# A change to a kernel

A Trainium2 kernel in Tile. Each change is traced through the code before it is run; then its result is given, and at the end why.

## The inputs

The reference program's inputs, by name, type and shape:

~~~text
x: float32 [8, 512, 256]
ctx_768: float32 [8, 64, 192]
mask_BxS2_bk0: bool [8, 64]
mask_BxS_bf1: bool [8, 512]
mask_BxS2_bf1: bool [8, 64]
L0_xattn_W_q: float32 [256, 512]
L0_xattn_W_k: float32 [192, 512]
L0_xattn_W_v: float32 [192, 512]
L0_xattn_W_o: float32 [512, 256]
L0_xattn_b_o: float32 [256]
L0_ffn_expert_sel: float32 [16, 256]
L0_ffn_keys: float32 [16, 256, 64]
L0_ffn_values: float32 [16, 64, 256]
L0_ffn_route_scale: float32 [1]
L1_xattn_Wq: float32 [256, 128]
L1_xattn_Wk: float32 [192, 128]
L1_xattn_Wv: float32 [192, 256]
L1_xattn_W_film_in: float32 [256, 512]
L1_xattn_b_film_in: float32 [512]
L1_xattn_W_film_out: float32 [256, 512]
L1_xattn_b_film_out: float32 [512]
L1_xattn_g_norm_in: float32 [256]
L1_xattn_b_norm_in: float32 [256]
L1_xattn_g_norm_out: float32 [256]
L1_xattn_b_norm_out: float32 [256]
L1_xattn_g_ffn: float32 [256]
L1_xattn_b_ffn: float32 [256]
L1_xattn_W1: float32 [256, 1024]
L1_xattn_b1: float32 [1024]
L1_xattn_W2: float32 [1024, 256]
L1_xattn_b2: float32 [256]
L1_xattn_log_dt: float32 [256]
L1_xattn_A_re: float32 [256, 64]
L1_xattn_A_im: float32 [256, 64]
L1_xattn_C_re: float32 [256, 64]
L1_xattn_C_im: float32 [256, 64]
L1_xattn_D_skip: float32 [256]
L1_xattn_mod_gate: float32 []
L1_ffn_gate_w: float32 [8, 256]
L1_ffn_ln_gamma: float32 [256]
L1_ffn_ln_beta: float32 [256]
L1_ffn_fc1s: float32 [8, 1024, 256]
L1_ffn_b1s: float32 [8, 1024]
L1_ffn_fc2s: float32 [8, 256, 1024]
L1_ffn_b2s: float32 [8, 256]
~~~

## The kernel

This version passes the check below. Parts that the changes do not touch are left out, as marked.

~~~python
import math
from types import SimpleNamespace
from contextlib import ExitStack
import concourse.bass as bass
import concourse.tile as tile
from concourse import mybir
from concourse._compat import with_exitstack
from concourse.masks import make_identity
F32 = mybir.dt.float32
I32 = mybir.dt.int32
U8 = mybir.dt.uint8
F16 = mybir.dt.float16
# ... lines 13 to 15 left out
AX = mybir.AxisListType
PSUM = bass.MemoryType.PSUM
DRAM = bass.MemoryType.DRAM
P = 128
B, S, D = 8, 512, 256
NT = B * S
TPB = S // P
NTILE = NT // P
SC, DC = 64, 192
H0, H1 = 8, 4
NE0, NE1 = 16, 8
FF = 1024
NF = FF // P
# ... lines 29 to 31 left out
CAP = NT // NE1
NQ = CAP // P
ROW = D + NE1
# ... lines 35 to 39 left out
IN_TIME = (0, 1, 3, 2)
SEARCH_ROUNDS = 13
BUILD_STEPS = 159
ROUND = 12582912.0
INV2PI = 1.0 / (2.0 * math.pi)
PI_A = 6.28125
PI_B = 2.0 * math.pi - PI_A
SIN_MAX = 3.1415925
LN2_A = 0.693359375
LN2_B = math.log(2.0) - LN2_A
@with_exitstack
def xattn_ffn_two_layers(ctx: ExitStack, tc: tile.TileContext, a: dict, out: bass.AP):
    nc = tc.nc
# ... lines 53 to 67 stand in the diff
        t = p.tile(shape, dtype, name=name)
        (eng or nc.sync).dma_start(t, src)
        return t
    def spread_row(p, name, src, eng=None):
        return load(p, name, src.partition_broadcast(P), [P, src.shape[0]], F32, eng)
    def bcast(ap, shape):
        return ap.to_broadcast(shape)
    def tiles(b):
        return slice(b * TPB, (b + 1) * TPB)
    xr = a["x"].rearrange("(t p) d -> p t d", p=P)
    outr = out.rearrange("(t p) d -> p t d", p=P)
    mid_x = dram.tile([NT, D], F32, name="mid_x")
    midr = mid_x.rearrange("(t p) d -> p t d", p=P)
    tab = dram.tile([NT, ROW], F32, name="tab")
    tabr = tab.rearrange("(t p) d -> p t d", p=P)
    ident = const.tile([P, P], F32, name="ident")
    make_identity(nc, ident)
    ident_h = const.tile([P, P], BF16, name="ident_h")
    nc.vector.tensor_copy(ident_h, ident)
    mhalf = const.tile([P, 1], F32, name="mhalf")
    nc.gpsimd.memset(mhalf, -0.5)
    Kf = const.tile([P, 12, D], F32, name="Kf")
    scores = const.tile([P, NTILE, NE1], F32, name="scores")
    def key_bias(p, src, name):
        m8 = p.tile([P, B * SC], U8, name=name + "_u8")
        nc.scalar.dma_start(m8, src.partition_broadcast(P))
        mb = p.tile([P, B * SC], F32, name=name)
        nc.vector.tensor_scalar(mb, m8, 1.0, FMAX, ALU.subtract, ALU.mult)
        return mb
    def inv_sqrt(dst, var):
# ... lines 98 to 107 stand in the diff
            nc.vector.bn_stats(st, src)
            nc.vector.bn_aggr(self.mv[:, t, :], st)
# ... lines 110 to 118 stand in the diff
                nc.gpsimd.tensor_tensor(r2, r2, self.mv[:, sl, 1], ALU.mult)
                inv_sqrt(r2, r2)
        def apply(self, dst, src, t):
# ... lines 122 to 146 stand in the diff
            due += [(t0 + (t1 - t0) * (k + 0.5) / n, i) for k in range(n)]
        for _, i in sorted(due):
            next(parts[i][0], None)
        for p in parts:
            assert next(p[0], "done") == "done", p
    def two_layers(first, rhs):
        acc = [ps_o() for _ in range(TPB // 2)]
        for f in range(NF):
            h = first(f)
            yield
# ... lines 157 to 162 left out
                    stop=(f == NF - 1 and j % 2 == 1),
                )
            yield
        return [v.rearrange("p (i d) -> p i d", i=2) for v in acc]
    eb = pool(ctx, "early_b")
    kblk = eb.tile([P, B, H1, SC], F32, name="kblk")
    nc.gpsimd.memset(kblk, 0.0)
    V1T = eb.tile([P, 2, B * SC], F32, name="V1T")
    sr, sl = ExitStack(), ExitStack()
    fw = pool(sr, "f0_c", side="right")
# ... lines 173 to 182 stand in the diff
    with ExitStack() as s0:
        wp = pool(s0, "a0_w")
        ctxT = load(wp, "ctxT", a["ctxT"].rearrange("(c p) s -> p c s", c=2), [96, 2, B * SC], eng=nc.scalar)
        wk = load(wp, "wk", a["Wk0"].rearrange("(c p) n -> p c n", c=2), [96, 2, 512], eng=nc.scalar)
        wqT = load(wp, "wqT", a["WqT0"].rearrange("(c p) n -> p c n", p=P), [P, 4, D], eng=nc.scalar)
        wv = load(wp, "wv", a["Wv0"].rearrange("(c p) n -> p c n", c=2), [96, 2, 512])
# ... lines 189 to 195 stand in the diff
        keys = load(fw, "keys", a["keys"].rearrange("(k p) n -> p k n", p=P), [P, 2, FF])
        vals = load(fw, "vals", a["vals"].rearrange("(c p) n -> p c n", p=P), [P, NF, D])
        selT = load(fw, "selT", a["selT"].rearrange("(k p) n -> p k n", p=P), [P, 2, NE0])
# ... lines 199 to 204 stand in the diff
                mm(ps, [(w[:, c, m * P : (m + 1) * P], ctxT[:, c, :]) for c in range(2)])
                nc.scalar.copy(dst[:, m, :], ps)
        for h in range(H0):
            r0 = 64 * (h % 2)
            for dq in range(2):
                ps = ps_m()
                mm(ps, [(wqT[r0 : r0 + 64, h // 2, dq * P : (dq + 1) * P], kT[r0 : r0 + 64, h // 2, :])])
                nc.vector.tensor_copy(M0[:, dq, :, h, :], ps.rearrange("p (b j) -> p b j", b=B))
        for b in range(B):
            for hp in range(2):
                ps = ps_m()
                for g in range(2):
                    for r0 in (0, 64):
                        c = 2 * hp + g
                        mm(
                            ps[r0 : r0 + 64, g * D : (g + 1) * D],
                            [(vT[r0 : r0 + 64, c, b * SC : (b + 1) * SC], wo[r0 : r0 + 64, c, :])],
                        )
                nc.vector.tensor_copy(VO[:, b, 2 * hp : 2 * hp + 2, :], ps.rearrange("p (g d) -> p g d", g=2))
        ps = ps_m()
        mm(ps, [(wk1[:, c, :], ctxT[:, c, :]) for c in range(2)])
        for h in range(H1):
            r = slice(32 * h, 32 * h + 32)
            nc.scalar.copy(kblk[r, :, h, :], ps[r].rearrange("p (b j) -> p b j", b=B))
        for m in range(2):
# ... lines 230 to 235 stand in the diff
        nc.gpsimd.iota(sp_i, [[1, NE0], [0, 64]], base=3 * NE0, channel_multiplier=-1)
        nc.vector.tensor_scalar(sp_i, sp_i, NE0 - 1, None, ALU.bitwise_and)
        nc.vector.tensor_scalar(spread.rearrange("p f n -> p (f n)"), sp_i, 0.0, None, ALU.is_equal)
    def conv_kernel(stack):
        kg = pool(stack, "kg")
        shp = [P, D]
        dskip = kg.tile([1, D], F32, name="dskip")
        Kt = kg.tile([P, TPB, D], F32, name="Kt")
        jv = kg.tile([P, 32], F32, name="jv")
        hv = kg.tile([P, 16], F32, name="hv")
# ... lines 246 to 256 left out
        def reduced(k, w):
            ts(k, w, INV2PI, ROUND, ALU.mult, ALU.add)
            yield
            ts(k, k, ROUND, None, ALU.subtract)
# ... lines 261 to 266 left out
        def params():
# ... lines 268 to 270 left out
            nc.gpsimd.memset(ph[0:64], math.pi / 2)
# ... lines 272 to 274 left out
            kts.append(pool(stack, "kt"))
        def params_in(kp):
# ... lines 277 to 283 left out
            ts(k, ldt, 1.0 / math.log(2.0), ROUND, ALU.mult, ALU.add)
            ts(k, k, ROUND, None, ALU.subtract)
# ... lines 286 to 300 left out
            nc.scalar.activation(em1, av, AF.Tanh, scale=0.5)
# ... lines 302 to 319 left out
            tt(er, er, q, ALU.subtract)
# ... lines 321 to 325 left out
            tt(nr, nr, t1, ALU.subtract)
# ... lines 327 to 343 left out
            tt(dci, dci, t1, ALU.subtract)
# ... lines 345 to 351 left out
        def u_part(c):
# ... lines 353 to 355 left out
            dsl = slice(d0, d0 + n)
            def per_d(v):
                return bcast(v[:, dsl].unsqueeze(2), shape)
            hb = bcast(hv.unsqueeze(1), shape)
# ... lines 360 to 383 left out
        def v_part(c):
# ... lines 385 to 387 left out
            dsl = slice(d0, d0 + n)
            def per_d(v):
                return bcast(v[:, dsl].unsqueeze(2), shape)
            jb = bcast(jv.unsqueeze(1), shape)
# ... lines 392 to 405 left out
            ps = ps_m()
            for d in range(n):
                mm(ps[0:32, d * 16 : (d + 1) * 16], [(e[:, d, :], U[:, (d0 + d) % (D // 2), :])])
# ... lines 409 to 411 left out
        def transform():
            FW = []
            for j, name in enumerate(("k_e", "k_w", "k_c", "k_k")):
                FW.append(kts[0].tile([P, 1024], F32, name=name))
                nc.sync.dma_start(FW[-1], a["FW"].rearrange("(j p) k -> p j k", p=P)[:, j, :])
            tt(Kt[0:1, 0, :], Kt[0:1, 0, :], dskip, ALU.add)
            for f in range(8):
                ps = ps_m()
                mm(ps[:, :D], [(FW[j][:, f * P : (f + 1) * P], Kt[:, j, :]) for j in range(TPB)])
                nc.scalar.copy(Kf[:, f, :], ps[:, :D])
                yield
            nc.vector.tensor_copy(Kf[:, 8:12, :], Kf[:, 0:4, :])
            nc.vector.tensor_copy(Kf[0:1, 8, :], Kf[0:1, 4, :])
            nc.vector.memset(Kf[0:1, 4, :], 0.0)
        yield from params()
        for half in range(2):
            for c in (2 * half, 2 * half + 1):
                yield from u_part(c)
            for c in range(4 * half, 4 * half + 4):
                yield from v_part(c)
# ... lines 432 to 455 stand in the diff
            sc = a0t.tile([P, H0, SC], F32, name="sc", bufs=4)
# ... lines 457 to 463 stand in the diff
            )
            mx = small.tile([P, H0], F32, name="mx0")
            nc.vector.tensor_reduce(mx, sc, AX.X, ALU.max)
            nc.vector.tensor_tensor(sc, sc, bcast(mx.unsqueeze(2), [P, H0, SC]), ALU.subtract)
            nc.scalar.activation(sc, sc, AF.Exp)
            sm = small.tile([P, H0], F32, name="sm0")
            nc.vector.tensor_reduce(sm, sc, AX.X, ALU.add)
            nc.vector.reciprocal(sm, sm)
# ... lines 472 to 484 stand in the diff
        scs = {}
        for j in range(TPB + 2):
            if j < TPB:
                scs[j] = weights(j)
                yield
            if j > 1:
                values(j - 2, scs.pop(j - 2))
                yield
        n_f0.close(b)
# ... lines 494 to 515 stand in the diff
        wrk = f0t.tile([P, TPB, NP], F32, name="wrk")
        for j in range(TPB):
            nc.vector.max(m8[:, j, :], lg[:, j, :])
        nc.vector.memset(m8[:, :, KTOP0:8], PAD)
        for j in range(TPB):
            nc.vector.match_replace(wrk[:, j, :], m8[:, j, :], lg[:, j, :], 2.0 * PAD)
        sel = f0t.tile([P, TPB, NE0], F32, name="sel")
        nc.vector.tensor_tensor(sel, wrk[:, :, 0:NE0], lg[:, :, 0:NE0], ALU.not_equal)
        nc.vector.tensor_tensor(w, w, sel, ALU.mult)
        sm = small.tile([P, TPB], F32, name="sm1")
# ... lines 526 to 554 stand in the diff
            nc.vector.tensor_tensor(h, h, wB, ALU.mult)
            return h
        for i, acc in enumerate((yield from two_layers(first, vals))):
            pair = xb[:, 2 * i : 2 * i + 2, :]
            nc.vector.tensor_tensor(pair, acc, pair, ALU.add)
            for j in (2 * i, 2 * i + 1):
                n_a1.rows(xb[:, j, :], b * TPB + j)
        n_a1.close(b)
        nc.sync.dma_start(midr[:, tiles(b), :], xb)
    build = conv_kernel(sl)
# ... lines 565 to 570 stand in the diff
        sl.close()
        ns.xb_p = pool(sx, "xb", 4)
# ... lines 573 to 578 stand in the diff
        ns.tm = a1c.tile([P, NTILE], F32, name="tm")
        nc.vector.tensor_scalar(ns.tm, tm8, 1.0 / H1, None, ALU.mult)
        with ExitStack() as st:
            tmp = pool(st, "a1_w")
            gb = [spread_row(tmp, n, a[n]) for n in ("g_in", "b_in")]
            ns.films = {
                "in": film_weights(tmp, "W_fi", "b_fi", "Fin", gb),
                "out": film_weights(tmp, "W_fo", "b_fo", "Fout"),
            }
        ns.FX = load(a1c, "FX", a["FX"].rearrange("(j p) k -> p j k", p=P), [P, 2, 1024])
        ns.a1t = pool(s2l, "a1_t", 2)
        ns.cvt = pool(s2l, "cv_t", 2)
    def dense():
        sr.close()
        late = pool(s2r, "late", side="right")
        ns.IW = load(late, "IW", a["IW"].rearrange("(f p) t -> p f t", p=P), [P, 8, 2 * P])
        ns.w1 = load(late, "w1", a["W1"].rearrange("(k p) n -> p k n", p=P), [P, 2, FF])
        ns.w2 = load(late, "w2", a["W2"].rearrange("(c p) n -> p c n", p=P), [P, NF, D])
        ns.gff = load(late, "gff", a["g_ffn"], [P, 2])
        ns.bff = load(late, "bff", a["b_ffn"], [P, 2])
        ns.b1 = load(late, "b1", a["b1"], [P, NF])
        ns.b2 = spread_row(late, "b2", a["b2"])
# ... lines 601 to 606 stand in the diff
        w = load(ns.a1c, name + "_w", a[wname].rearrange("(k p) n -> p k n", p=P), [P, 2, 2 * D])
        brow = ns.a1c.tile([65, 2 * D], F32, name=name + "_b")
        nc.sync.dma_start(brow[64:65, :], a[bname].rearrange("(o d) -> o d", o=1))
        nc.vector.tensor_scalar(brow[64:65, :], brow[64:65, :], ns.gate[64:65, :], None, ALU.mult)
        nc.vector.tensor_scalar(brow[64:65, :D], brow[64:65, :D], 1.0, None, ALU.add)
        nc.vector.tensor_scalar(w, w, ns.gate, None, ALU.mult)
        if gb is not None:
            for rows, v in ((slice(0, P), w), (slice(64, 65), brow[64:65].unsqueeze(1))):
                n = rows.stop - rows.start
                s, h = v[:, :, :D], v[:, :, D:]
                g, b_ = (bcast(t[rows].unsqueeze(1), [n, v.shape[1], D]) for t in gb)
                t = tmp.tile([P, 2, D], F32, name=name + "_t")[rows, : v.shape[1]]
                nc.vector.tensor_tensor(t, s, b_, ALU.mult)
                nc.vector.tensor_tensor(h, h, t, ALU.add)
                nc.vector.tensor_tensor(s, s, g, ALU.mult)
# ... lines 622 to 628 stand in the diff
        nc.gpsimd.tensor_copy(F[64:65, :], brow[64:65, :])
        return F
    xbs, xis, ams = {}, {}, {}
    def attend1(b):
# ... lines 633 to 643 stand in the diff
        yield
# ... lines 645 to 651 stand in the diff
            )
            sc = ns.a1t.tile([P, H1, SC], F32, name="sc1", bufs=5)
# ... lines 654 to 660 stand in the diff
            )
            scs.append(sc)
        yield
        for j in range(TPB):
            t = b * TPB + j
            sc = scs[j]
            wrk = ns.a1t.tile([P, H1, SC], F32, name="wrk1", bufs=3)
            top = ns.a1t.tile([P, H1, KTOP1], F32, name="top", bufs=3)
            sm = small.tile([P, H1], F32, name="sm2")
            nmx = small.tile([P, H1], F32, name="nmx")
# ... lines 671 to 679 left out
            nc.vector.tensor_tensor(wrk, wrk, sc, ALU.not_equal)
            for h in range(H1):
                nc.scalar.activation(
                    top[:, h, :], top[:, h, :], AF.Exp, bias=nmx[:, h : h + 1], accum_out=sm[:, h : h + 1]
                )
                nc.scalar.activation(sc[:, h, :], sc[:, h, :], AF.Exp, bias=nmx[:, h : h + 1])
            nc.vector.reciprocal(sm, sm)
            nc.vector.tensor_scalar(sm, sm, ns.tm[:, t : t + 1], None, ALU.mult)
            nc.gpsimd.tensor_tensor(wrk, wrk, bcast(sm.unsqueeze(2), [P, H1, SC]), ALU.mult)
            nc.gpsimd.tensor_tensor(sc, sc, wrk, ALU.mult)
# ... lines 690 to 696 stand in the diff
        nc.scalar.copy(amT[0:SC, :], pa[0:SC, :])
# ... lines 698 to 706 stand in the diff
    KfX = Kf[:, 4:12, :].rearrange("p (c f) d -> p f c d", c=2)
    def convolve(b):
        xb, xi, amT = xbs[b], xis[b], ams.pop(b)
        Fout = film("out", b)
        fold = [ns.cvt.tile([P, 2, D], F32, name="fold%d" % i, bufs=1) for i in range(2)]
        nc.vector.tensor_tensor(fold[0], xi[:, 0:2, :], xi[:, 2:4, :], ALU.add)
        nc.gpsimd.tensor_tensor(fold[1], xi[:, 0:2, :], xi[:, 2:4, :], ALU.subtract)
# ... lines 714 to 720 stand in the diff
                    [
                        (ns.FX[:, h, (4 * c + f) * P : (4 * c + f + 1) * P], fold[(c + f // 2) % 2][:, h, :])
                        for h in range(2)
                    ],
                )
            xf = ps.rearrange("p (c d) -> p c d", c=2)
            for o, (kk, op) in enumerate(((Kf8, ALU.subtract), (KfX, ALU.add))):
                t = ns.cvt.tile([P, 2, D], F32, name="t%d" % o)
                nc.vector.tensor_tensor(t, xf, kk[:, f], ALU.mult)
                y = ns.cvt.tile([P, D], F32, name="yf", bufs=10)
                nc.gpsimd.tensor_tensor(y, t[:, 0, :], t[:, 1, :], op)
# ... lines 732 to 738 stand in the diff
            even = ns.cvt.tile([P, D], F32, name="even")
            nc.scalar.copy(even, ps[:, :D])
            for j, op in ((h, ALU.add), (h + 2, ALU.subtract)):
                t = b * TPB + j
                yv = ns.cvt.tile([P, D], F32, name="yv")
# ... lines 744 to 750 stand in the diff
                nc.gpsimd.tensor_tensor(xi[:, j, :], yv, u, ALU.add)
                n_f1.rows(xi[:, j, :], t)
                yield
# ... lines 754 to 770 stand in the diff
            return g
        for i, acc in enumerate((yield from two_layers(first, ns.w2))):
            pair = xi[:, 2 * i : 2 * i + 2, :]
            nc.vector.tensor_tensor(pair, acc, pair, ALU.add)
            for j in (2 * i, 2 * i + 1):
                n_out.rows(xi[:, j, :], b * TPB + j)
        n_out.close(b)
    def settle(b):
        xb, xi = xbs[b], xis[b]
        for j in range(TPB):
            t = b * TPB + j
            r = ns.zt_p.tile([P, D], F32, name="r_out", bufs=2)
            n_out.apply(r, xi[:, j, :], t)
            nc.gpsimd.tensor_tensor(r, r, ns.gout, ALU.mult)
            nc.gpsimd.tensor_tensor(r, r, ns.bout, ALU.add)
            nc.vector.tensor_tensor(xb[:, j, :], xb[:, j, :], r, ALU.add)
            n_z.rows(xb[:, j, :], t)
            yield
        n_z.close(b)
# ... lines 790 to 814 stand in the diff
        for i, j in enumerate(IN_TIME[2:]):
            nc.gpsimd.tensor_copy(zt[:, j, D:], scores[:, b * TPB + 2 + i, :])
        nc.sync.dma_start(tabr[:, sl, :], zt)
    def once(action):
        action()
        yield
    T2 = 8.0
# ... lines 822 to 833 stand in the diff
        parts += [
            (attend1(b), 20, t + 0.05, t + 1),
            (convolve(b), 12, t + 1.2, t + 2.2),
            (dense1(b), 18, t + 2.25, t + 3.25),
            (settle(b), 5, t + 3.3, t + 3.45),
            (offer(b), 2, t + 3.7, t + 3.9),
        ]
    parts.append((once(s2l.close), 1, T2 + B + 1.25, T2 + B + 1.25))
    emit(parts)
    s2r.close()
    sx.close()
    last = pool(ctx, "last")
    gam = load(last, "gam", a["gamma"], [P, 2])
    bet = load(last, "bet", a["beta"], [P, 2])
    bb1 = load(last, "bb1", a["b1s"], [P, NE1 * NF])
    bb2 = last.tile([P, NE1, D], F32, name="bb2")
# ... lines 850 to 852 left out
    tok = last.tile([P, NTILE], F32, name="tok")
    tok4 = tok.rearrange("p (b i) -> p b i", i=TPB)
    for i, j in enumerate(IN_TIME):
        nc.gpsimd.iota(
            tok4[:, :, i],
            [[S, B]],
# ... lines 859 to 876 left out
    nc.vector.tensor_scalar(same_i, same_i, NE1 - 1, None, ALU.bitwise_and)
# ... lines 878 to 881 left out
    step = last.tile([P, SEARCH_ROUNDS, 3], F32, name="step")
    for r in range(SEARCH_ROUNDS):
        nc.vector.tensor_scalar(step[:, r, :], third, 2.0 ** (-1 - 2 * r), None, ALU.mult)
    wpool = pool(ctx, "fc_w", 2)
    def fc_weights(e):
        f1 = wpool.tile([P, 2, FF], F32, name="fc1")
        nc.sync.dma_start(f1, a["fc1T"][e].rearrange("(k p) n -> p k n", p=P))
        f2 = wpool.tile([P, NF, D], F32, name="fc2")
        nc.sync.dma_start(f2, a["fc2T"][e].rearrange("(c p) n -> p c n", p=P))
        return f1, f2
# ... lines 892 to 898 stand in the diff
    thr = last.tile([P, 1], F32, name="thr")
    nc.vector.memset(thr, 0.0)
    for r in range(SEARCH_ROUNDS):
        cand = small.tile([P, 3], F32, name="cand")
        nc.vector.tensor_scalar(cand, step[:, r, :], thr, None, ALU.add)
        cnt = small.tile([P, 3], F32, name="cnt")
        for i in range(3):
            ge = small.tile([P, 2 * P], F16, name="ge")
            nc.vector.tensor_scalar(
                ge, sT, cand[:, i : i + 1], None, ALU.is_ge, ALU.add, accum_out=cnt[:, i : i + 1]
            )
        cnt_h = small.tile([P, 3], F16, name="cnt_h")
        nc.vector.tensor_copy(cnt_h, cnt)
        pso = ps_o()
        mm(pso[:, :3], [(same, cnt_h)])
        ok = small.tile([P, 3], F32, name="ok")
        taken = small.tile([P, 1], F32, name="taken")
        nc.vector.tensor_scalar(ok, pso[:, :3], CAP - 0.5, None, ALU.is_ge, ALU.add, accum_out=taken)
# ... lines 917 to 923 stand in the diff
    slot = last.tile(shp, F16, name="slot")
    tokq = last.tile([P, NE1, NTILE, NQ], F16, name="tokq")
    with ExitStack() as s7:
        sp = pool(s7, "sel_p")
        cat = sp.tile([P, 2, NE1, NTILE], F16, name="cat")
        tb = sp.tile([P, NE1], F32, name="tb")
        nc.vector.tensor_copy(tb, pst[:, :NE1])
        tbb = bcast(tb.unsqueeze(2), shp)
        nc.vector.tensor_tensor(cat[:, 0], by_e, tbb, ALU.is_gt)
        nc.vector.tensor_tensor(cat[:, 1], by_e, tbb, ALU.is_equal)
        catf = cat.rearrange("p g e t -> p (g e t)")
        total = ps_m()
        mm(total, [(ones_h, catf)])
        within = ps_m()
        cat4 = catf.rearrange("p (n i) -> p n i", i=TPB)
        within4 = within.rearrange("p (n i) -> p n i", i=TPB)
        mm(within4[:, :, 0:2], [(behind, cat4[:, :, 0:2])])
        mm(within4[:, :, 2:4], [(behind_m, cat4[:, :, 2:4])])
        seg = sp.tile([P, 2 * NE1, NTILE], F32, name="seg")
        nc.gpsimd.memset(seg, 1.0)
        nc.gpsimd.memset(seg[:, :, 0:1], 0.0)
        run = sp.tile([P, 2, NE1, NTILE], F32, name="run")
# ... lines 946 to 949 left out
        pos2 = sp.tile([P, 2, NE1, NTILE], F32, name="pos2")
        pos2f = pos2.rearrange("p g e t -> p (g e t)")
        nc.vector.tensor_tensor(pos2f, runf, within, ALU.add)
        nc.vector.tensor_tensor(
            pos2[:, 1], pos2[:, 1], bcast(run[:, 0, :, NTILE - 1 : NTILE], shp), ALU.add
        )
        nc.vector.scalar_tensor_tensor(pos2f, pos2f, OUT_OF_LIST, catf, ALU.subtract, ALU.mult)
        pos = sp.tile(shp, I32, name="pos")
        nc.vector.scalar_tensor_tensor(pos, pos2[:, 0], OUT_OF_LIST, pos2[:, 1], ALU.add, ALU.add)
        part = sp.tile([P, 2, NE1, NTILE], I32, name="part")
# ... lines 960 to 962 left out
        tkb = bcast(tok.unsqueeze(1), shp)
# ... lines 964 to 967 left out
    wk2 = pool(ctx, "x_t", 2)
    yp = pool(ctx, "x_y", 3 * NQ)
    def listed(e):
        hot = wk2.tile([P, NTILE, P], F16, name="hot")
        nc.vector.tensor_tensor(
            hot,
            bcast(iota_a.unsqueeze(1), [P, NTILE, P]),
            bcast(slot[:, e, :].unsqueeze(2), [P, NTILE, P]),
# ... lines 976 to 978 left out
        mm(pso[:, :NQ], [(hot[:, t, :], tokq[:, e, t, :]) for t in range(NTILE)])
        idx = wk2.tile([P, NQ], I32, name="idx", bufs=3)
        nc.vector.tensor_scalar(idx, pso[:, :NQ], TOK_SHIFT, None, ALU.add)
        ys = []
        for q in range(NQ):
# ... lines 984 to 987 left out
                in_=tab[:, :],
                in_offset=bass.IndirectOffsetOnAxis(ap=idx[:, q : q + 1], axis=0),
            )
            ys.append(y)
        return idx, ys
    lists = {0: listed(0)}
    for e in range(NE1):
        f1, f2 = fcs.pop(e)
        if e + 1 < NE1:
            lists[e + 1] = listed(e + 1)
# ... lines 998 to 1004 stand in the diff
            mm(ps, [(f1[:, k, f * P : (f + 1) * P], yT[:, k, :]) for k in range(2)])
            c = e * NF + f
            nc.scalar.activation(gT[:, f, :], ps, AF.Gelu_apprx_tanh, bias=bb1[:, c : c + 1])
        for q in range(NQ):
            pso = ps_o()
            mm(pso[:, :D], [(gT[:, f, q * P : (q + 1) * P], f2[:, f, :]) for f in range(NF)])
            o = wk2.tile([P, D], F32, name="o", bufs=2 * NQ)
            nc.vector.tensor_tensor(o, pso[:, :D], bb2[:, e, :], ALU.add)
            nc.vector.tensor_scalar(o, o, ys[q][:, D + e : D + e + 1], None, ALU.mult)
            nc.gpsimd.indirect_dma_start(
# ... lines 1015 to 1020 left out
        if e + 2 < NE1:
            fcs[e + 2] = fc_weights(e + 2)
def _places():
    import numpy as np
    p = np.arange(P)
    return np.concatenate([p, P + p, S - 1 - p, S - P - 1 - p])
def _dft():
    import numpy as np
    n = 2 * S
    t = np.arange(S, dtype=np.float64)[:, None]
    k = np.concatenate([np.arange(0, S, 2), np.arange(1, S, 2)])
    ki = k.copy()
    ki[0] = S
# ... lines 1034 to 1036 left out
    fw[:, S] = np.where(np.arange(S) % 2 == 0, 1.0, -1.0)
    h = 2.0 * np.arange(S // 2, dtype=np.float64)[:, None] + 1.0
# ... lines 1039 to 1041 left out
    w = np.full(2 * S, 2.0 / n)
    w[0] = w[S] = 1.0 / n
    iw = fx.T * w[:, None]
    return [np.ascontiguousarray(v.astype(np.float32)) for v in (fw, fx, iw)]
def _layout(i):
    import numpy as np
    i = {k: np.asarray(v) for k, v in i.items()}
    def c(v):
        return np.ascontiguousarray(v)
    def cols(v):
        return c(v.reshape(-1, P).T)
    def twice(v):
        return c(np.concatenate([v.T, v.T], axis=0))
    fw, fx, iw = _dft()
# ... lines 1056 to 1061 stand in the diff
        "tmask": cols(i["mask_BxS_bf1"][:, place]),
        "WqT0": c(i["L0_xattn_W_q"].T),
        "Wk0": c(i["L0_xattn_W_k"]),
        "Wv0": c(i["L0_xattn_W_v"]),
        "Wo0": c(i["L0_xattn_W_o"]),
        "b_o": c(i["L0_xattn_b_o"]),
        "selT": c(i["L0_ffn_expert_sel"].T),
        "keys": c(i["L0_ffn_keys"].transpose(1, 0, 2).reshape(D, FF)),
        "vals": c(i["L0_ffn_values"].reshape(FF, D)),
        "route_scale": c(i["L0_ffn_route_scale"]),
        "Wq1": c(i["L1_xattn_Wq"]),
# ... lines 1073 to 1082 left out
        "g_ffn": cols(i["L1_xattn_g_ffn"]),
        "b_ffn": cols(i["L1_xattn_b_ffn"]),
        "W1": c(i["L1_xattn_W1"]),
        "b1": cols(i["L1_xattn_b1"]),
# ... lines 1087 to 1089 left out
        "A_re": twice(i["L1_xattn_A_re"]),
        "A_im": twice(i["L1_xattn_A_im"]),
        "C_re": twice(i["L1_xattn_C_re"]),
        "C_im": twice(i["L1_xattn_C_im"]),
        "D_skip": c(i["L1_xattn_D_skip"]),
        "mod_gate": c(i["L1_xattn_mod_gate"].reshape(1)),
        "gwT": c(i["L1_ffn_gate_w"].T),
        "gamma": cols(i["L1_ffn_ln_gamma"]),
        "beta": cols(i["L1_ffn_ln_beta"]),
        "fc1T": c(i["L1_ffn_fc1s"].transpose(0, 2, 1)),
        "b1s": cols(i["L1_ffn_b1s"]),
        "fc2T": c(i["L1_ffn_fc2s"].transpose(0, 2, 1)),
        "b2s": c(i["L1_ffn_b2s"].reshape(-1)),
# ... lines 1103 to 1106 left out
def kernel(**inputs):
# ... lines 1108 to 1115 left out
    out = nc.dram_tensor("out_0", (NT, D), F32, kind="ExternalOutput").ap()
# ... lines 1117 to 1119 left out
    y = r.results[0]["out_0"].reshape(B, S, D)
    back = y.copy()
    back[:, _places(), :] = y
    return back
~~~

## The check

Each version is built for the chip and then run in the instruction-level simulator with its race detector on. The run must end, and the outputs must be finite and agree with the reference within bounds. A version can fail by a data race, a semaphore race, a deadlock, NaN or inf, wrong values, a read of memory that it has not written, or a refusal by the build. The simulator fills memory that was never written with NaN and refuses most reads of bytes that still belong to an earlier tile. Tile gives a tile its slot at its first write; tiles of one tag take their slots in the order in which the code first writes them, while other ready work may be reordered; a deadlock over slots is found when the kernel is built. The race detector takes semaphore waits and drains, with what follows from them, as order. Queue order serves between TensorE's matmuls and transposes, except in the row-tile case below; on another engine it does not order a compute instruction's write after an earlier compute instruction's read, whatever the distance. It also counts as data races, when nothing orders them, two engines on one PSUM bank and 32-partition quadrant, reads included; two matmuls from different row tiles of one tiling mode into one bank and quadrant; and two Pool instructions in which different Q7 cores both read or both write the same 16 partitions, the cores being counted from each operand's start partition. A wait on an engine's compute instruction covers its earlier compute instructions. Most reads of SBUF or PSUM bytes last written under another tensor's name are refused, padding included.

## Change 1, to the kernel above

~~~diff
--- before.py
+++ after.py
@@ -53,15 +53,19 @@
     def pool(stack, name, bufs=1, **kw):
         return stack.enter_context(tc.tile_pool(name=name, bufs=bufs, **kw))
     const = pool(ctx, "const")
-    pt = pool(ctx, "pt", 2, space=PSUM)
-    pm = pool(ctx, "pm", 4, space=PSUM)
+    pt = [pool(ctx, "pt%d" % i, 1, space=PSUM) for i in range(2)]
+    pm = [pool(ctx, "pm%d" % i, 2, space=PSUM) for i in range(2)]
     po = pool(ctx, "po", 2, space=PSUM)
     small = pool(ctx, "small", 4)
     dram = pool(ctx, "dram", 1, space=DRAM)
-    def ps_t():
-        return pt.tile([P, 512], F32, name="ps_t")
-    def ps_m():
-        return pm.tile([P, 512], F32, name="ps_m")
+    turn = [0]
+    def ps_t(i):
+        return pt[i].tile([P, 512], F32, name="ps_t")
+    def ps_m(i=None):
+        if i is None:
+            turn[0] += 1
+            i = turn[0] % 2
+        return pm[i].tile([P, 512], F32, name="ps_m")
     def ps_o():
         return po.tile([P, 512], F32, name="ps_o")
     def load(p, name, src, shape, dtype=F32, eng=None):
@@ -98,10 +102,10 @@
         nc.gpsimd.tensor_scalar(dst, var, EPS, None, ALU.add)
         nc.gpsimd.tensor_tensor(dst, dst, bcast(mhalf, dst.shape), ALU.pow)
     class Norm:
-        def __init__(self, name, twice=False):
+        def __init__(self, name, twice=False, scale_only=False):
             self.mv = const.tile([P, NTILE, 2], F32, name="mv_" + name)
             self.rs = const.tile([P, NTILE], F32, name="rs_" + name)
-            self.nm = const.tile([P, NTILE], F32, name="nm_" + name)
+            self.nm = None if scale_only else const.tile([P, NTILE], F32, name="nm_" + name)
             self.r2 = const.tile([P, NTILE], F32, name="r2_" + name) if twice else None
         def rows(self, src, t):
             st = small.tile([P, 6], F32, name="bnst")
@@ -110,9 +114,10 @@
         def close(self, b):
             sl = tiles(b)
             inv_sqrt(self.rs[:, sl], self.mv[:, sl, 1])
-            nc.vector.scalar_tensor_tensor(
-                self.nm[:, sl], self.mv[:, sl, 0], -1.0, self.rs[:, sl], ALU.mult, ALU.mult
-            )
+            if self.nm is not None:
+                nc.vector.scalar_tensor_tensor(
+                    self.nm[:, sl], self.mv[:, sl, 0], -1.0, self.rs[:, sl], ALU.mult, ALU.mult
+                )
             if self.r2 is not None:
                 r2 = self.r2[:, sl]
                 nc.gpsimd.tensor_tensor(r2, self.rs[:, sl], self.rs[:, sl], ALU.mult)
@@ -122,25 +127,37 @@
             nc.scalar.activation(
                 dst, src, AF.Identity, bias=self.nm[:, t : t + 1], scale=self.rs[:, t : t + 1]
             )
-    n_a0, n_f0, n_f1, n_out = Norm("a0"), Norm("f0"), Norm("f1"), Norm("out")
+    n_a0, n_f0 = Norm("a0", scale_only=True), Norm("f0", scale_only=True)
+    n_f1, n_out = Norm("f1"), Norm("out")
     n_a1, n_z = Norm("a1", True), Norm("z", True)
-    def transposed(p, rows, name, evict=None):
-        pts = [ps_t() for _ in range(D // P)]
-        for j in range(TPB):
-            r = rows(j)
-            for k in range(D // P):
-                nc.tensor.transpose(pts[k][:, j * P : (j + 1) * P], r[:, k * P : (k + 1) * P], ident)
-        dst = p.tile([P, D // P, S], F32, name=name)
+    def transposed(i, p, rows, name, evict=None, **kw):
+        dst = p.tile([P, D // P, S], F32, name=name, **kw)
         for k in range(D // P):
+            ps = ps_t((i + k) % 2 if i > 1 else i)
+            for j, r in enumerate(rows):
+                nc.tensor.transpose(ps[:, j * P : (j + 1) * P], r[:, k * P : (k + 1) * P], ident)
             if evict is None:
-                nc.scalar.copy(dst[:, k, :], pts[k])
+                nc.scalar.copy(dst[:, k, :], ps)
             else:
-                evict(dst[:, k, :], pts[k], k)
+                evict(dst[:, k, :], ps, k)
         return dst
     def mm(ps, pairs):
         n = len(pairs)
         for i, (lhsT, rhs) in enumerate(pairs):
             nc.tensor.matmul(ps, lhsT, rhs, start=(i == 0), stop=(i == n - 1))
+    center = [const.tile([P, P], F32, name="center%d" % i) for i in range(2)]
+    nc.vector.tensor_scalar(center[0], ident, 1.0 / D, None, ALU.subtract)
+    nc.gpsimd.memset(center[1], -1.0 / D)
+    def centered(w, n):
+        for c in range(0, n, 512):
+            cols = slice(c, min(c + 512, n))
+            pss = []
+            for m in range(2):
+                ps = ps_m()[:, : cols.stop - c]
+                mm(ps, [(center[(k + m) % 2], w[:, k, cols]) for k in range(2)])
+                pss.append(ps)
+            for m in range(2):
+                nc.vector.tensor_copy(w[:, m, cols], pss[m])
     def emit(parts):
         due = []
         for i, (g, n, t0, t1) in enumerate(parts):
@@ -173,10 +190,15 @@
     xa = pool(sr, "xa", 3, side="right")
     f0t = pool(sr, "f0_t", 2, side="right")
     xs = {}
+    xt = pool(sl, "xt", 2)
+    xts = {}
+    xTr = a["xT"].rearrange("(k p) t -> p k t", p=P)
     def load_x(b):
         xs[b] = xa.tile([P, TPB, D], F32, name="xa")
         nc.sync.dma_start(xs[b], xr[:, tiles(b), :])
-    load_x(0)
+    def load_xT(b):
+        xts[b] = xt.tile([P, 2, S], F32, name="xT")
+        nc.sync.dma_start(xts[b], xTr[:, :, b * S : (b + 1) * S])
     cw = pool(sl, "a0_c")
     M0 = cw.tile([P, 2, B, H0, SC], F32, name="M0")
     VO = cw.tile([P, B, H0 // 2, D], F32, name="VO")
@@ -189,7 +211,9 @@
         wo = load(wp, "wo", a["Wo0"].rearrange("(c p) n -> p c n", p=P), [P, 4, D])
         mb0 = key_bias(cw, a["mask0"], "mb0")
         bo = spread_row(cw, "bo", a["b_o"], nc.scalar)
-        load_x(1)
+        for b in range(2):
+            load_xT(b)
+            load_x(b)
         load_x(2)
         wk1 = load(wp, "wk1", a["Wk1"].rearrange("(c p) n -> p c n", c=2), [96, 2, P])
         wv1 = load(wp, "wv1", a["Wv1"].rearrange("(c p) n -> p c n", c=2), [96, 2, D])
@@ -199,6 +223,13 @@
         rsc = spread_row(fw, "rsc", a["route_scale"])
         kT = wp.tile([P, 4, B * SC], F32, name="kT")
         vT = wp.tile([P, 4, B * SC], F32, name="vT")
+        sq = wp.tile([P, 4], F32, name="sq")
+        nc.vector.tensor_reduce(sq, wqT, AX.X, ALU.add)
+        nc.vector.tensor_scalar(sq, sq, 0.125 / D, None, ALU.mult)
+        for c in range(4):
+            nc.vector.tensor_scalar(
+                wqT[:, c, :], wqT[:, c, :], 0.125, sq[:, c : c + 1], ALU.mult, ALU.subtract
+            )
         for w, dst in ((wk, kT), (wv, vT)):
             for m in range(4):
                 ps = ps_m()
@@ -230,6 +261,8 @@
             ps = ps_m()
             mm(ps, [(wv1[:, c, m * P : (m + 1) * P], ctxT[:, c, :]) for c in range(2)])
             nc.scalar.copy(V1T[:, m, :], ps)
+    centered(keys, FF)
+    centered(selT, NE0)
     spread = fw.tile([3 * NE0, NF, P], BF16, name="spread")
     with ExitStack() as st:
         sp_i = pool(st, "f0_i").tile([3 * NE0, FF], I32, name="sp_i")
@@ -432,24 +465,18 @@
         yield from transform()
     a0t = pool(sl, "a0_t", 2)
     def attend0(b):
-        xb = xs[b]
+        xb, xT = xs[b], xts.pop(b)
         for j in range(TPB):
             n_a0.rows(xb[:, j, :], b * TPB + j)
+            nc.gpsimd.tensor_tensor(xb[:, j, :], xb[:, j, :], bo, ALU.add)
         n_a0.close(b)
-        def rows(j):
-            xn = a0t.tile([P, D], F32, name="xn")
-            n_a0.apply(xn, xb[:, j, :], b * TPB + j)
-            nc.gpsimd.tensor_tensor(xb[:, j, :], xb[:, j, :], bo, ALU.add)
-            return xn
-        yield
-        xnT = transposed(a0t, rows, "xnT")
         yield
         def weights(j):
-            ps = ps_m()
+            ps = ps_m(0)
             mm(
                 ps,
                 [
-                    (xnT[:, k, j * P : (j + 1) * P], M0[:, k, b, :, :].rearrange("p h j -> p (h j)"))
+                    (xT[:, k, j * P : (j + 1) * P], M0[:, k, b, :, :].rearrange("p h j -> p (h j)"))
                     for k in range(2)
                 ],
             )
@@ -457,7 +484,7 @@
             nc.vector.scalar_tensor_tensor(
                 sc,
                 ps.rearrange("p (h j) -> p h j", h=H0),
-                0.125,
+                n_a0.rs[:, b * TPB + j : b * TPB + j + 1],
                 bcast(mb0[:, b * SC : (b + 1) * SC].unsqueeze(1), [P, H0, SC]),
                 ALU.mult,
                 ALU.add,
@@ -472,13 +499,13 @@
             nc.gpsimd.tensor_tensor(sc, sc, bcast(sm.unsqueeze(2), [P, H0, SC]), ALU.mult)
             return sc
         def values(j, sc):
-            pe = ps_t()
+            pe = ps_t(0)
             scf = sc.rearrange("p h j -> p (h j)")
             for q in range(4):
                 nc.tensor.transpose(pe[:, q * P : (q + 1) * P], scf[:, q * P : (q + 1) * P], ident)
             eT = a0t.tile([P, 4, P], F32, name="eT")
             nc.scalar.copy(eT.rearrange("p q t -> p (q t)"), pe)
-            ps = ps_m()
+            ps = ps_m(0)
             mm(ps[:, :D], [(eT[:, q, :], VO[:, b, q, :]) for q in range(4)])
             nc.vector.tensor_tensor(xb[:, j, :], ps[:, :D], xb[:, j, :], ALU.add)
             n_f0.rows(xb[:, j, :], b * TPB + j)
@@ -494,22 +521,24 @@
     routed = {}
     def route0(b):
         xb = xs[b]
-        def rows(j):
-            xn = f0t.tile([P, D], F32, name="xn")
-            n_f0.apply(xn, xb[:, j, :], b * TPB + j)
-            return xn
-        xnT = transposed(f0t, rows, "xnT")
+        xT = transposed(1, f0t, [xb[:, j, :] for j in range(TPB)], "xT0")
         yield
-        psr = ps_m()
+        psr = ps_m(1)
         for j in range(TPB):
             mm(
                 psr[:, j * NE0 : (j + 1) * NE0],
-                [(xnT[:, k, j * P : (j + 1) * P], selT[:, k, :]) for k in range(2)],
+                [(xT[:, k, j * P : (j + 1) * P], selT[:, k, :]) for k in range(2)],
             )
         NP = NE0 + 8 - KTOP0
         lg = f0t.tile([P, TPB, NP], F32, name="lg")
         nc.gpsimd.memset(lg[:, :, NE0:NP], PAD)
-        nc.vector.tensor_copy(lg[:, :, 0:NE0], psr[:, : TPB * NE0].rearrange("p (j e) -> p j e", j=TPB))
+        rs = n_f0.rs[:, tiles(b)]
+        nc.vector.tensor_tensor(
+            lg[:, :, 0:NE0],
+            psr[:, : TPB * NE0].rearrange("p (j e) -> p j e", j=TPB),
+            bcast(rs.unsqueeze(2), [P, TPB, NE0]),
+            ALU.mult,
+        )
         w = f0t.tile([P, TPB, NE0], F32, name="w")
         nc.scalar.activation(w, lg[:, :, 0:NE0], AF.Sigmoid)
         m8 = f0t.tile([P, TPB, 8], F32, name="m8")
@@ -526,29 +555,29 @@
         nc.vector.tensor_reduce(sm, w, AX.X, ALU.add)
         nc.vector.tensor_scalar(sm, sm, 1e-9, None, ALU.max)
         nc.vector.reciprocal(sm, sm)
+        nc.vector.scalar_tensor_tensor(sm, sm, rsc, rs, ALU.mult, ALU.mult)
         nc.vector.tensor_tensor(w, w, bcast(sm.unsqueeze(2), [P, TPB, NE0]), ALU.mult)
-        nc.vector.tensor_scalar(w, w, rsc, None, ALU.mult)
         w3 = f0t.tile([P, TPB, 3, NE0], BF16, name="w3")
         for i in range(3):
             nc.vector.tensor_copy(w3[:, :, i, :], w)
             if i < 2:
                 nc.vector.tensor_tensor(w, w, w3[:, :, i, :], ALU.subtract)
         yield
-        pw = pt.tile([P, 1024], BF16, name="ps_t")
+        pw = pt[1].tile([P, 1024], BF16, name="ps_t")
         for j in range(TPB):
             nc.tensor.transpose(
                 pw[: 3 * NE0, j * P : (j + 1) * P], w3[:, j].rearrange("p i e -> p (i e)"), ident_h
             )
         wT = f0t.tile([3 * NE0, S], BF16, name="wT")
         nc.scalar.copy(wT, pw[: 3 * NE0, :S])
-        routed[b] = xnT, wT
+        routed[b] = xT, wT
     def experts0(b):
         xb = xs[b]
-        xnT, wT = routed.pop(b)
+        xT, wT = routed.pop(b)
         def first(f):
-            ps = ps_m()
-            mm(ps, [(keys[:, k, f * P : (f + 1) * P], xnT[:, k, :]) for k in range(2)])
-            wB = ps_m()
+            ps = ps_m(1)
+            mm(ps, [(keys[:, k, f * P : (f + 1) * P], xT[:, k, :]) for k in range(2)])
+            wB = ps_m(1)
             mm(wB, [(spread[:, f, :], wT)])
             h = f0t.tile([P, S], F32, name="hT", bufs=3)
             nc.scalar.activation(h, ps, AF.Relu)
@@ -565,6 +594,9 @@
     def staged(b):
         load_x(b)
         yield
+    def staged_T(b):
+        load_xT(b)
+        yield
     ns = SimpleNamespace()
     s2l, s2r, sx = ExitStack(), ExitStack(), ExitStack()
     def convolving():
@@ -573,6 +605,8 @@
         ns.xi_p = pool(sx, "xi", 4)
         a1c = ns.a1c = pool(s2l, "a1_c")
         ns.wq1 = load(a1c, "wq1", a["Wq1"].rearrange("(k p) n -> p k n", p=P), [P, 2, P])
+        centered(ns.wq1, P)
+        nc.vector.tensor_scalar(ns.wq1, ns.wq1, 1.0 / math.sqrt(32.0), None, ALU.mult)
         gate = ns.gate = spread_row(a1c, "gate", a["mod_gate"])
         ns.mb1 = key_bias(a1c, a["mask2"], "mb1")
         tm8 = load(a1c, "tm8", a["tmask"], [P, NTILE], U8)
@@ -601,6 +635,7 @@
         ns.gout = spread_row(late, "gout", a["g_out"])
         ns.bout = spread_row(late, "bout", a["b_out"])
         ns.gwT = load(late, "gwT", a["gwT"].rearrange("(k p) n -> p k n", p=P), [P, 2, NE1])
+        centered(ns.gwT, NE1)
         ns.f1t = pool(s2r, "f1_t", 2, side="right")
         ns.zt_p = pool(s2r, "z_t", side="right")
     def film_weights(tmp, wname, bname, name, gb=None):
@@ -622,7 +657,7 @@
         return w, brow
     def film(which, b):
         w, brow = ns.films[which]
-        ps = ps_m()
+        ps = ps_m(0)
         mm(ps[0:SC, :], [(V1T[:, k, b * SC : (b + 1) * SC], w[:, k, :]) for k in range(2)])
         F = ns.a1t.tile([65, 2 * D], F32, name="F" + which, bufs=1)
         nc.scalar.copy(F[0:SC, :], ps[0:SC, :])
@@ -633,11 +668,8 @@
         xb = xbs[b] = ns.xb_p.tile([P, TPB, D], F32, name="xb")
         nc.sync.dma_start(xb, midr[:, tiles(b), :])
         xi = xis[b] = ns.xi_p.tile([P, TPB, D], F32, name="xi")
-        def rows(j):
-            n_a1.apply(xi[:, j, :], xb[:, j, :], b * TPB + j)
-            return xi[:, j, :]
-        uT = transposed(ns.a1t, rows, "uT")
-        psq = ps_m()
+        uT = transposed(0, ns.a1t, [xb[:, j, :] for j in range(TPB)], "uT", bufs=1)
+        psq = ps_m(0)
         mm(psq, [(ns.wq1[:, k, :], uT[:, k, :]) for k in range(2)])
         qT = ns.a1t.tile([P, S], F32, name="qT")
         nc.scalar.copy(qT, psq)
@@ -645,7 +677,7 @@
         am = ns.a1t.tile([P, TPB, SC], F32, name="am")
         scs = []
         for j in range(TPB):
-            ps = ps_m()
+            ps = ps_m(0)
             mm(
                 ps[:, : H1 * SC],
                 [(qT[:, j * P : (j + 1) * P], kblk[:, b].rearrange("p h j -> p (h j)"))],
@@ -654,7 +686,7 @@
             nc.vector.scalar_tensor_tensor(
                 sc,
                 ps[:, : H1 * SC].rearrange("p (h j) -> p h j", h=H1),
-                1.0 / math.sqrt(32.0),
+                n_a1.rs[:, b * TPB + j : b * TPB + j + 1],
                 bcast(ns.mb1[:, b * SC : (b + 1) * SC].unsqueeze(1), [P, H1, SC]),
                 ALU.mult,
                 ALU.add,
@@ -690,7 +722,7 @@
             nc.vector.tensor_reduce(am[:, j, :], sc.rearrange("p h j -> p j h"), AX.X, ALU.add)
         yield
         Fin = film("in", b)
-        pa = ps_t()
+        pa = ps_t(0)
         for j in range(TPB):
             nc.tensor.transpose(pa[0:SC, j * P : (j + 1) * P], am[:, j, :], ident)
         amT = ams[b] = ns.a1t.tile([65, S], F32, name="amT")
@@ -698,9 +730,10 @@
         nc.gpsimd.memset(amT[64:65, :], 1.0)
         for j in range(TPB):
             t = b * TPB + j
-            ps = ps_m()
+            ps = ps_m(0)
             mm(ps, [(amT[:, j * P : (j + 1) * P], Fin)])
             v = xi[:, j, :]
+            n_a1.apply(v, xb[:, j, :], t)
             nc.vector.scalar_tensor_tensor(v, v, n_a1.r2[:, t : t + 1], ps[:, :D], ALU.mult, ALU.mult)
             nc.vector.tensor_tensor(v, v, ps[:, D:], ALU.add)
     Kf8 = Kf[:, 0:8, :].rearrange("p (c f) d -> p f c d", c=2)
@@ -714,7 +747,7 @@
         yield
         yf = [None] * 8
         for f in range(4):
-            ps = ps_m()
+            ps = ps_m(0)
             for c in range(2):
                 mm(
                     ps[:, c * D : (c + 1) * D],
@@ -732,7 +765,7 @@
                 yf[4 * o + f] = y
             yield
         for h in range(2):
-            ps = ps_m()
+            ps = ps_m(0)
             for i, part in enumerate(((0, 1, 6, 7), (4, 5, 2, 3))):
                 mm(ps[:, i * D : (i + 1) * D], [(ns.IW[:, f, h * P : (h + 1) * P], yf[f]) for f in part])
             yield
@@ -744,7 +777,7 @@
                 nc.vector.tensor_tensor(yv, even, ps[:, D:], op)
                 u = ns.cvt.tile([P, D], F32, name="u")
                 n_a1.apply(u, xb[:, j, :], t)
-                psf = ps_m()
+                psf = ps_m(0)
                 mm(psf, [(amT[:, j * P : (j + 1) * P], Fout)])
                 nc.vector.tensor_tensor(yv, yv, psf[:, :D], ALU.mult)
                 nc.vector.tensor_tensor(yv, yv, psf[:, D:], ALU.add)
@@ -754,17 +787,16 @@
         n_f1.close(b)
     def dense1(b):
         xi = xis[b]
-        def rows(j):
-            hn = ns.f1t.tile([P, D], F32, name="hn")
-            n_f1.apply(hn, xi[:, j, :], b * TPB + j)
+        hn = ns.f1t.tile([P, TPB, D], F32, name="hn", bufs=1)
+        for j in range(TPB):
+            n_f1.apply(hn[:, j, :], xi[:, j, :], b * TPB + j)
             nc.gpsimd.tensor_tensor(xi[:, j, :], xi[:, j, :], ns.b2, ALU.add)
-            return hn
         def affine(dst, src, k):
             nc.scalar.activation(dst, src, AF.Identity, bias=ns.bff[:, k : k + 1], scale=ns.gff[:, k : k + 1])
-        hT = transposed(ns.f1t, rows, "hT1", affine)
+        hT = transposed(1, ns.f1t, [hn[:, j, :] for j in range(TPB)], "hT1", affine)
         yield
         def first(f):
-            ps = ps_m()
+            ps = ps_m(1)
             mm(ps, [(ns.w1[:, k, f * P : (f + 1) * P], hT[:, k, :]) for k in range(2)])
             g = ns.f1t.tile([P, S], F32, name="gT", bufs=4)
             nc.scalar.activation(g, ps, AF.Gelu, bias=ns.b1[:, f : f + 1])
@@ -790,25 +822,35 @@
         z = zs[b] = ns.zt_p.tile([P, TPB, D], F32, name="z")
         for j in range(TPB):
             n_z.apply(z[:, j, :], xb[:, j, :], b * TPB + j)
-            nc.gpsimd.tensor_tensor(xb[:, j, :], xb[:, j, :], z[:, j, :], ALU.add)
     zs = {}
     def offer(b):
         xis.pop(b)
         xb, z = xbs.pop(b), zs.pop(b)
-        zT = transposed(ns.zt_p, lambda j: z[:, j, :], "zT")
+        zT = transposed(1, ns.zt_p, [xb[:, j, :] for j in range(TPB)], "zT")
         yield
+        for j in range(TPB):
+            nc.gpsimd.tensor_tensor(xb[:, j, :], xb[:, j, :], z[:, j, :], ALU.add)
         zt = ns.zt_p.tile([P, TPB, ROW], F32, name="zt")
         for j in range(TPB):
             t = b * TPB + j
             nc.scalar.activation(zt[:, j, :D], z[:, j, :], AF.Identity, scale=n_z.r2[:, t : t + 1])
-        ps = ps_m()
-        for i, j in enumerate(IN_TIME):
+        ps = ps_m(1)
+        for j in range(TPB):
             mm(
-                ps[:, i * NE1 : (i + 1) * NE1],
+                ps[:, j * NE1 : (j + 1) * NE1],
                 [(zT[:, k, j * P : (j + 1) * P], ns.gwT[:, k, :]) for k in range(2)],
             )
         sl = tiles(b)
-        nc.scalar.activation(scores[:, sl, :], ps[:, : TPB * NE1].rearrange("p (j e) -> p j e", j=TPB), AF.Tanh)
+        lg = small.tile([P, TPB, NE1], F32, name="lg1")
+        nc.vector.tensor_tensor(
+            lg,
+            ps[:, : TPB * NE1].rearrange("p (j e) -> p j e", j=TPB),
+            bcast(n_z.rs[:, sl].unsqueeze(2), [P, TPB, NE1]),
+            ALU.mult,
+        )
+        for i, j in ((0, 0), (2, 3), (3, 2)):
+            n = 2 if i == 0 else 1
+            nc.scalar.activation(scores[:, b * TPB + i : b * TPB + i + n, :], lg[:, j : j + n, :], AF.Tanh)
         nc.vector.tensor_scalar(scores[:, sl, :], scores[:, sl, :], 1.0, 0.5, ALU.add, ALU.mult)
         nc.sync.dma_start(outr[:, sl, :], xb)
         nc.gpsimd.tensor_copy(zt[:, 0:2, D:], scores[:, b * TPB : b * TPB + 2, :])
@@ -822,12 +864,14 @@
     parts = [(build, BUILD_STEPS, 1.2, 7.8)]
     for b in range(B):
         parts += [
-            (attend0(b), 11, b, b + 1),
+            (attend0(b), 9, b, b + 1),
             (route0(b), 3, b + 1.05, b + 1.35),
             (experts0(b), 17, b + 1.5, b + 2.4),
         ]
         if b >= 3:
-            parts.append((staged(b), 2, b - 0.55, b - 0.45))
+            parts.append((staged(b), 1, b - 0.5, b - 0.5))
+        if b >= 2:
+            parts.append((staged_T(b), 1, b - 0.6, b - 0.6))
     parts += [(once(convolving), 1, T2, T2), (once(dense), 1, B + 1.45, B + 1.45)]
     for b in range(B):
         t = T2 + b
@@ -892,7 +936,7 @@
     fcs = {e: fc_weights(e) for e in range(2)}
     scores_f = scores.rearrange("p t e -> p (t e)")
     sT = last.tile([P, 2 * P], F32, name="sT")
-    pst = ps_t()
+    pst = ps_t(0)
     for h in range(2):
         nc.tensor.transpose(pst[:, h * P : (h + 1) * P], scores_f[:, h * P : (h + 1) * P], ident)
     nc.vector.tensor_copy(sT, pst[:, : 2 * P])
@@ -917,7 +961,7 @@
         nc.vector.scalar_tensor_tensor(thr, taken, 2.0 ** (-1 - 2 * r), thr, ALU.mult, ALU.add)
     thr_w = last.tile([P, P], F32, name="thr_w")
     nc.vector.tensor_copy(thr_w, bcast(thr, [P, P]))
-    pst = ps_t()
+    pst = ps_t(1)
     nc.tensor.transpose(pst[:, :P], thr_w, ident)
     by_e = scores.rearrange("p t e -> p e t")
     shp = [P, NE1, NTILE]
@@ -998,7 +1042,7 @@
         idx, ys = lists.pop(e)
         def affine(dst, src, k):
             nc.scalar.activation(dst, src, AF.Identity, bias=bet[:, k : k + 1], scale=gam[:, k : k + 1])
-        yT = transposed(wk2, lambda q, ys=ys: ys[q], "yT", affine)
+        yT = transposed(2, wk2, ys, "yT", affine)
         gT = wk2.tile([P, NF, CAP], F32, name="gT2")
         for f in range(NF):
             ps = ps_m()
@@ -1056,6 +1100,7 @@
     place = _places()
     return {
         "x": c(i["x"][:, place, :].reshape(NT, D)),
+        "xT": c(i["x"][:, place, :].reshape(NT, D).T),
         "ctxT": c(i["ctx_768"].reshape(B * SC, DC).T),
         "mask0": c(i["mask_BxS2_bk0"].reshape(-1)),
         "mask2": c(i["mask_BxS2_bf1"].reshape(-1)),
~~~

### Trace

**Step 1. The hunks, in order.**
- PSUM: `pt` becomes two pools of 1 slot, `pm` two pools of 2; `po` keeps 2.
- `Norm`: `nm` is absent for `n_a0`, `n_f0`.
- `transposed` takes a pool index and a list, and takes one PSUM tile per `k`.
- New `center`, `centered` (in-place centring of weights by matmul).
- New pool `xt` on `sl`, input `xT`, `load_xT`.
- `wqT` is centred and scaled by 0.125; `keys`, `selT` are centred.
- `attend0`, `route0`, `experts0` use raw `x` and scale by `rs` afterwards.
- `staged_T`; `wq1`, `gwT` centred.
- `film`, `attend1`, `convolve` use `ps_m(0)`, `ps_t(0)`; `dense1` uses index 1 and `hn` with `bufs=1`.
- The `xb += z` add moves into `offer`; scores go through `lg1`.
- Step counts change; tail calls get indices; `_layout` gains `"xT"`.

**Step 2. PSUM banks.** The count is 1+1+2+2+2 = 8, as before. `pw` is 1024 bf16 = 2 KiB, one bank. In `transposed` each `k` fills its tile and evicts it before the next `ps_t`, so one slot serves both trips. For `i = 2` the indices are 0, then 1.

**Step 3. Can two slots per `pm` pool deadlock?** A cycle needs a reader of a tile that depends on a tile allocated two or more places later in the same pool.
- `centered`: `turn` alternates, so `pss[0]` and `pss[1]` land in different pools. Both copies need only those two matmul groups.
- `experts0.first`: `ps` and `wB` both come from `pm[1]`, which is two slots, and both are read before the `yield`.
- `attend0`: the yields of its loop follow complete `weights` and `values` calls.
- `convolve`: `ps = ps_m(0)` is held across a `yield`, and is read by `tensor_tensor(yv, even, ps[:, D:], op)` for both `j`. Call it A. `psf` for `j = h` is B; its readers need `yv`, which needs A only. A `yield` follows, then A's second read, then `psf` C.

Between these, `attend1(b+1)` allocates from `pm[0]`. An interleaved tile X takes B's slot once B's readers finish. X's readers do not need C. A's second read needs only a `yv` slot (2 buffers), whose earlier holder depends on B-type tiles allocated earlier. If X, Y come between A and B, X takes the second slot, Y follows X's release, and B follows Y's. Their readers (`Fin`, `xi`) hang on batch b+1 work and on `bufs=1` tiles read by earlier-traced instructions. A slot goes to a tile at first write from the free pool, so A staying put blocks nobody. No cycle forms.

**Step 4. Step counts against `assert next(p[0], "done") == "done"`.** `attend0` now has 1 yield, 4 from `weights` and 4 from `values`: 9. With `n = 9`, nine calls end at the ninth yield and the assertion's call runs `n_f0.close(b)` only after all other parts, which would be far too late. The passing count must be compared. Before, the body had 2 yields around `transposed` and n was 11. The diff removes one yield: `yield`, `xnT = ...` go and the `yield` after them stays. So the count was 2+4+4 = 10 yields with n = 11: ten yields plus one finishing call. The loop `range(TPB + 2)` gives `weights` for j = 0..3 and `values` for j = 2..5, so 8 is right. The new body has 9 yields and needs 10 calls, but has 9.

**Step 5. What that shift does.** The ninth call stops at the `yield` after `values(3, ...)`. `n_f0.close(b)` stands after the loop, so it is traced in the final loop of `emit`, where `next` returns "done" and the assertion holds. No refusal comes from it. All eight `n_f0.close(b)` calls are therefore traced after every due step. Do they themselves read written data? `n_f0.mv[:, sl]` is written by `n_f0.rows` in `values`, and `mhalf` and `rs_f0` are in `const`, still open. They build.

**Step 6. Who reads `n_f0.rs` first?** `route0(b)`, due from b+1.05, has `rs = n_f0.rs[:, tiles(b)]` and multiplies `psr` by `bcast(rs.unsqueeze(2), ...)` on its second call. The only writer of `rs_f0` is `inv_sqrt(self.rs[:, sl], ...)` in `close`. For b = 0 the read of columns 0..3 is traced at about time 1.2; the write comes after time 20. Dependencies follow trace order, so the later write is ordered after the read, as write-after-read. For b = 3, columns 12..15, and b = 7, columns 28..31, the same holds. The read meets bytes never written under the name `rs_f0`. `const` is the first pool, and `rs_f0` is first written late, so either its bytes are fresh or they carry another name.

Is the convention of the passing code really yields plus one? `route0` has 2 yields and n = 3; `experts0` has 16 yields from `two_layers` and n = 17; `offer` has 1 yield and n = 2; `settle` has 4 and n = 5; `convolve` has 1+4+2+4 = 11 and n = 12. The convention holds throughout. `staged` with n = 1 is harmless, because nothing follows its yield. Lines 472 to 484 and 485 to 493 are fully printed or in the diff and hold no other `close`.

**Step 7. Remaining places.**
- `xt`: 2 slots; `load_xT(2)` is due at 1.4, after `attend0(0)` has read slot 0, and before `attend0(2)` pops it at 2.06. Added: 2 × 4 KiB, while `xnT` (2 × 4 KiB) and `xn` leave `a0t`.
- `center`: `center[(k+m) % 2]` is I − 1/D on diagonal blocks and −1/D elsewhere, the centring matrix. Both groups are traced before the copies into `w`.
- `wqT`: row mean over D removed, 0.125 applied to both terms. The constant matches.
- `n_a0.rows` reads `xb` before `bo` is added; `xT` is raw input.
- `route0`: `relu(rs·h) = rs·relu(h)` as `rs > 0`, and `rs` is folded into `sm`. `rsc` as pointer scalar needs [P, 1], as its earlier use did.
- `attend1`: `n_a1.apply(v, ...)` writes `xi[:, j]` before its use.
- `offer`: the transposes read `xb` before the add; score order (0,1,3,2) equals `IN_TIME`.
- Lines 671 to 679 of `attend1` are left out.

**Step 8. Weighing.** Banks, slots, operands and algebra close. One fault is certain on every schedule: `(attend0(b), 9, ...)` leaves `n_f0.close(b)` untraced until after `route0(b)` reads `n_f0.rs`. The first bad event is a VectorE read of unwritten `rs_f0` columns 0..3. By the stated rules this ends either as a refused read of unwritten memory or as NaN carried through `lg`, `w` and `xb` to the output. The read comes before any NaN result, so the forecast is a read of memory never written, with NaN as second choice.

Verdict before the run: it reads memory that it has not written, or goes out of bounds (chance of passing: 3 in 100).

### Result

The version read memory that it had not written, or went out of bounds.

~~~text
RuntimeError: Attempt to read data for sbuf tensor rs_f0_94 (id: 14) accessed memory that's uninitialized
~~~

## Trying a fix

Steps 4 to 6 found it: `rs_f0_94` is the tile `rs_f0` of `n_f0`, read in `route0` before any `n_f0.close(b)` is traced. Nine yields need ten calls, so the count beside `attend0(b)` has to be at least 10. The other printed counts match their yields or skip nothing.

~~~diff
--- before.py
+++ after.py
@@ -865,5 +865,5 @@
     for b in range(B):
         parts += [
-            (attend0(b), 9, b, b + 1),
+            (attend0(b), 10, b, b + 1),
             (route0(b), 3, b + 1.05, b + 1.35),
             (experts0(b), 17, b + 1.5, b + 2.4),
~~~

The tenth call falls due at b + 0.95, so `n_f0.close(b)` is traced before `route0(b)` starts at b + 1.05, and for b = 7 before `sl` closes at 8. No tile or byte is added. The build already passed with nearly the same order. What remains is a fault hidden by the early stop: a race later on, or values changed by centring and late scaling that flip a routing choice. Chance of passing: 87 in 100.

The patched version passed the check.

The run confirms that one more call for `attend0` closes the refused read; it was not run on a chip. The patch cures the fault and takes back no part of the change. "The other printed counts match their yields" reaches beyond the print: `two_layers`, `attend1` and `conv_kernel` have left-out lines, so the counts of 17, 18, 20 and `BUILD_STEPS` rest partly on a guess.

## Why change 1 failed

The deciding rule comes from `emit`: it calls `next` n times, so statements after the last `yield` need one call more than there are yields. Before the change, 10 yields with n = 11 had `close` traced before `route0` used `n_f0.apply`. The code settles that a chip would be harmed too: router logits and expert weights would be scaled by stale SBUF bytes (not run).

The trace in hindsight. Steps 4 to 6 decided it.

Step 6 has two false statements. "The write comes after time 20": the last due step is the second call of `offer(7)`, at 15 + 3.7 + 0.15 = 18.85, and the write follows it in the closing loop. "The convention holds throughout": the `once(...)` parts have one yield and n = 1.

The 16 yields of `experts0` rested on partly left-out lines of `two_layers`, and step 3 on left-out lines of `attend1`. The message settles a refused read over NaN. The patched version keeps the split PSUM pools and passed, so Tile found no slot deadlock. No second fault showed.

To carry over. When a change adds or removes a `yield` in a generator driven by a fixed step count, recount the yields and check that the code after the last `yield` still gets a call before its readers are traced. An assertion that only checks exhaustion does not catch a count that is one short.
